# A change to a kernel

A Trainium2 kernel in Tile for eight cores. Each change is traced through the code before it is run; then its result is given, and at the end why.

## The inputs

From the reference program:

~~~python
kernel_name = 'mk_adaln_d1_jaxref_r8_7c9596'
~~~

The reference program's inputs, by name, type and shape, before any split over the cores:

~~~text
L0_attn_x: bfloat16 [4, 1024, 128]
L0_attn_W_q: bfloat16 [128, 128]
L0_attn_W_k: bfloat16 [128, 128]
L0_attn_W_v: bfloat16 [128, 128]
L0_attn_W_o: bfloat16 [128, 128]
L0_attn_gn_weight: bfloat16 [128]
L0_attn_gn_bias: bfloat16 [128]
L0_ffn_router_w: bfloat16 [8, 128]
L0_ffn_router_b: bfloat16 [8]
L0_ffn_w1: bfloat16 [8, 512, 128]
L0_ffn_b1: bfloat16 [8, 512]
L0_ffn_w2: bfloat16 [8, 128, 512]
L0_ffn_b2: bfloat16 [8, 128]
L0_ffn_ln_w: bfloat16 [128]
L0_ffn_ln_b: bfloat16 [128]
L0_c: bfloat16 [4, 128]
L0_wmod: bfloat16 [128, 768]
~~~

## The kernel

This version passes the check below. Lines that stand in the diff are not repeated here, as marked.

~~~python
import numpy as np
import ml_dtypes
import concourse.bass as bass
import concourse.tile as tile
from concourse import mybir
BF = mybir.dt.bfloat16
F32 = mybir.dt.float32
U32 = mybir.dt.uint32
ALU = mybir.AluOpType
ACT = mybir.ActivationFunctionType
ENG = mybir.EngineType
RG = [list(range(8))]
AX = ("core_a", "core_b", "hbm")
NH, DH, T = 16, 8, 512
def input_shard_spec():
    return {
        "L0_attn_x": (("core_a", "core_b"), "hbm", None),
        "L0_c": (("core_a", "core_b"), None),
        "L0_ffn_w1": (AX, None, None),
        "L0_ffn_w2": (AX, None, None),
    }
def _consts():
    gam = 1.0 - 2.0 ** (-5.0 - np.arange(NH, dtype=np.float64))
    gch = np.repeat(gam, DH)
    p = np.arange(128)
    i = np.arange(T)
    ident = np.eye(128)
    qtab = gch[:, None] ** i[None, :] / np.sqrt(DH)
    tok = (np.arange(4) * 128)[None, :, None] + p[:, None, None]
    vtab = gch[None, None, :] ** (-tok)
    mask = ((p % 64)[:, None] <= np.arange(64)[None, :]).astype(float)
    bd = (p[:, None] // 8 == p[None, :] // 8).astype(float)
    hm = ((p // 8) % 4)[:, None] == np.arange(4)[None, :]
    iota8 = np.broadcast_to(np.arange(8.0), (128, 8))
    zf = np.eye(128)
    zf[0, :] = -1.0
    zf[:, 0] = 0.0
    sel = np.zeros((128, 8, 128))
    sel[np.arange(8), np.arange(8), 0] = 1.0
    ca = np.concatenate([ident, mask, bd, iota8], 1).astype(ml_dtypes.bfloat16)
    cb = np.concatenate([qtab, vtab.reshape(128, 512)], 1).astype(ml_dtypes.bfloat16)
    bdg = bd * (gch**T)[:, None]
    cf = np.concatenate([bd / 16.0, bdg, hm.astype(float)], 1).astype(np.float32)
    cc = np.concatenate([zf, sel.reshape(128, 1024)], 1).astype(ml_dtypes.bfloat16)
    return ca, cb, cf, cc
def kernel(tc: tile.TileContext, ins: dict, outs: list) -> None:
    with tc.manual_schedule(
        engines={ENG.PE, ENG.DVE, ENG.Activation, ENG.Pool, ENG.SP}
    ):
        _body(tc, ins, outs)
def _body(tc, ins, outs):
    from contextlib import ExitStack
    nc = tc.nc
    x = ins["L0_attn_x"]
    out = outs[0]
    tabs = _consts()
    ca_d, cb_d, cf_d, cz_d = (
        nc.inline_tensor(t, name=f"tabs_{i}") for i, t in enumerate(tabs)
    )
    V, S_, PE, G = nc.vector, nc.scalar, nc.tensor, nc.gpsimd
    XAX = mybir.AxisListType.X
    with ExitStack() as es:
        pool = es.enter_context(tc.sbuf_pool(name="sb", bufs=1))
        work = es.enter_context(tc.sbuf_pool(name="wk", bufs=4))
        ps = es.enter_context(tc.psum_pool(name="ps", bufs=1))
        def sb(shape, dt, name):
            return pool.tile(shape, dt, name=name)
        def bank(b, shape, dt, name):
            return ps.tile(shape, dt, name=name, tag=f"bank{b}", bufs=1)
        w_mine = sb([128, 2, 512], BF, "w_mine")
        w1_all = sb([128, 8, 512], BF, "w1_all")
        w2_all = sb([128, 8, 512], BF, "w2_all")
        sx_mine = sb([128, 8], F32, "sx_mine")
        sx_all = sb([128, 18, 8], F32, "sx_all")
# ... lines 75 to 81 stand in the diff
        wn = sb([128, 4, 128], BF, "wn")
        cat = sb([128, 328], BF, "cat")
        cbt = sb([128, 1024], BF, "cbt")
        czt = sb([128, 1152], BF, "czt")
        cft = sb([128, 260], F32, "cft")
        rwn = sb([8, 128], BF, "rwn")
        c_col = sb([128, 1], BF, "c_col")
# ... lines 89 to 95 stand in the diff
        lnb = sb([128, 128], BF, "lnb")
        vz = sb([128, 4, 4, 128], BF, "vz")
        eps5 = sb([128, 1], F32, "eps5")
        eps12 = sb([128, 1], F32, "eps12")
        mhalf = sb([128, 2], F32, "mhalf")
        xn2 = sb([128, 4, 128], BF, "xn2")
        sink = sb([128, 1], F32, "sink")
        def col(ap):
            return ap.rearrange("o c -> c o")
        vpid = V.partition_id()
        pslot = V.snap((vpid & 6) + 9 - (vpid & 1) * 9)
        cc = es.enter_context(
            tc.collective(
# ... lines 109 to 117 stand in the diff
        sync = nc.sync
        sync.dma_start(out=x_own[:], in_=x[0].rearrange("(p n) c -> p n c", n=4))
        nc.scalar.dma_start(out=c_col[:], in_=col(ins["L0_c"][:, :]))
        sync.dma_start(out=cat[:], in_=ca_d[:, :])
        sync.dma_start(out=wmod[:], in_=ins["L0_wmod"][:, :])
        sync.dma_start(out=wn[:, 2, :], in_=ins["L0_attn_W_v"][:, :])
        sync.dma_start(out=wn[:, 1, :], in_=ins["L0_attn_W_k"][:, :])
        sync.dma_start(out=wn[:, 0, :], in_=ins["L0_attn_W_q"][:, :])
        sync.dma_start(
            out=w1n[:], in_=ins["L0_ffn_w1"][0].rearrange("(p f) h -> p f h", f=4)
        )
        G.dma_start(out=w2n[:], in_=ins["L0_ffn_w2"][0])
        G.dma_start(out=wn[:, 3, :], in_=ins["L0_attn_W_o"][:, :])
        G.dma_start(out=rwn[:], in_=ins["L0_ffn_router_w"][:, :])
        G.dma_start(out=gn_col[:, 0:1], in_=col(ins["L0_attn_gn_weight"][None, :]))
        G.dma_start(out=gn_col[:, 1:2], in_=col(ins["L0_attn_gn_bias"][None, :]))
        sync.dma_start(out=cbt[:], in_=cb_d[:, :])
        sync.dma_start(out=cft[:], in_=cf_d[:, :])
        sync.dma_start(out=czt[:], in_=cz_d[:, :])
        sync.dma_start(out=b1n[:], in_=ins["L0_ffn_b1"][:, :])
        sync.dma_start(
            out=lnw[:], in_=ins["L0_ffn_ln_w"][None, :].broadcast_to([128, 128])
        )
        sync.dma_start(
            out=lnb[:], in_=ins["L0_ffn_ln_b"][None, :].broadcast_to([128, 128])
# ... lines 143 to 152 stand in the diff
        gavg, bdg, hm = cft[:, 0:128], cft[:, 128:256], cft[:, 256:260]
        zf = czt[:, 0:128]
        def sel(e, k=8):
            return czt[0:k, 128 + 128 * e : 256 + 128 * e]
        wz = sb([128, 512], BF, "wz")
# ... lines 158 to 168 stand in the diff
        th = sb([128, 1], F32, "th")
        scf = sb([128, 1], F32, "scf")
        sc = sb([128, 2], BF, "sc")
        sc_rep = sb([128, 2, 128], BF, "sc_rep")
        st1 = sb([128, 4, 6], F32, "st1")
        mv1 = sb([128, 4, 2], F32, "mv1")
        rs1 = sb([128, 4], F32, "rs1")
        S_.activation(th[:], c_col[:], ACT.Tanh, scale=0.5)
        S_.activation(sink[:], sink[:], ACT.Sqrt)
        for n in range(3):
            V.bn_stats(st1[:, n, :], x_own[:, n, :])
        V.tensor_scalar(th[:], th[:], 0.5, 0.5, ALU.mult, ALU.add)
        V.bn_stats(st1[:, 3, :], x_own[:, 3, :])
        V.tensor_tensor(scf[:], th[:], c_col[:], ALU.mult)
        for n in range(2):
            V.bn_aggr(mv1[:, n, :], st1[:, n, :])
        V.tensor_copy(sc[:, 0:1], scf[:])
        for n in range(2, 4):
# ... lines 187 to 193 stand in the diff
        wt_ps = bank(0, [128, 384], BF, "wt_ps")
        w1_ps = bank(2, [128, 512], BF, "w1_ps")
        wT = sb([128, 384], BF, "wT")
        def mod_col(n, k):
            for j in range(2):
                PE.matmul(
                    mod_ps[:, n : n + 1], lhsT=wmod[:, k * 128 : (k + 1) * 128],
                    rhs=sc[:, j : j + 1], start=(j == 0), stop=(j == 1),
# ... lines 202 to 207 stand in the diff
        hT = sb([128, 512], BF, "hT")
        hTv = hT[:].rearrange("c (p n) -> c n p", n=4)
        V.reciprocal(rs1[:], rs1[:])
        xt = [bank(4 + h, [128, 2, 128], BF, f"xt{h}") for h in range(2)]
        for n in range(4):
            V.tensor_scalar(
                xn[:, n, :], x_own[:, n, :], mv1[:, n, 0:1], rs1[:, n : n + 1],
                ALU.subtract, ALU.mult,
            )
            PE.transpose(xt[n // 2][:, n % 2, :], xn[:, n, :], ident)
            if n == 0:
                V.tensor_copy(modc[:], mod_ps[:])
            if n == 1:
                V.tensor_scalar(modc[:, 1:4:2], modc[:, 1:4:2], 1.0, None, ALU.add)
        S_.copy(wT[:], wt_ps[:])
        S_.activation(hTv[:, 0:2, :], xt[0][:], ACT.Identity, bias=sa, scale=ca1)
# ... lines 224 to 233 stand in the diff
        k_ps = bank(7, [128, 4, 128], F32, "k_ps")
        for dst, o in ((v_ps, 256), (k_ps, 128)):
            for t in range(4):
                PE.matmul(
                    dst[:, t, :], lhsT=hT[:, t * 128 : (t + 1) * 128],
                    rhs=wT[:, o : o + 128], start=True, stop=True,
# ... lines 240 to 270 stand in the diff
            return bass.AP(
                tensor=zv.tensor, offset=zv.offset, ap=[list(zv.ap[0])] + mr + [[1, 8]]
            )
        for t in range(4):
            V.tensor_tensor(
                vz_view(t, 0, 128, "mr"),
                v_ps[:, t, :].rearrange("p (r m e) -> p m r e", r=4, m=4),
                vtab[:, t * 128 : (t + 1) * 128].rearrange(
                    "p (r m e) -> p m r e", r=4, m=4
                ),
                ALU.mult,
# ... lines 282 to 301 stand in the diff
        def scores(tp, r, b):
            sp = bank(b, [128, 512], F32, f"sc{tp}{r}")
            sc_ps[tp, r] = sp
            return sp
        def score_mm(tp, rs):
            for w in range(2):
                for r in rs:
                    for s in range(2):
                        c = 4 * tp + 2 * w + s
                        PE.matmul(
                            sc_ps[tp, r][64 * s : 64 * s + 64, w * 256 : w * 256 + 256],
                            lhsT=kT[32 * r : 32 * r + 32, c * 64 : c * 64 + 64],
                            rhs=qm[32 * r : 32 * r + 32, c, :, :],
                            start=True, stop=True,
                        )
        def score_copy(tp, r):
            S_.copy(Ar[:, 4 * tp + r, :], sc_ps[tp, r][:])
        def score_mask(tp, r, direct=False):
            src = sc_ps[tp, r][:] if direct else Ar[:, 4 * tp + r, :]
            V.tensor_tensor(
                A[r][:, 2 * tp : 2 * tp + 2].rearrange("p w m i -> p (w m) i"),
                src.rearrange("p (w i) -> p w i", i=64),
                mask[:, None, :].to_broadcast([128, 8, 64]),
# ... lines 325 to 331 stand in the diff
            PE.matmul(
                sts[c // 4][:, c % 4, :], lhsT=ktok[0:p1, t, :],
                rhs=vz_view(t, 0, p1, "rm"), start=start, stop=True,
                skip_group_check=True,
            )
        def states(c):
            for t in range(c // 2):
                st_mm(c, t, 128, c == 4 and t == 0)
            if c % 2:
                st_mm(c, c // 2, 64, False)
        for t in range(4):
            st_mm(0, t, 128, t == 0)
        for c in range(1, 4):
            states(c)
        V.tensor_tensor(stm[:], sts[0][:, 0, :], bdg, ALU.mult)
        V.tensor_reduce(
            sx_mine[:], stm[:].rearrange("p (h e) -> p e h", e=8), XAX, ALU.add
        )
        inc_x = cc.remote_dma_broadcast_einops(
            sx_all[:, 0:8, :], sx_mine[:], remote_sem=cc.sems[1],
# ... lines 352 to 392 stand in the diff
            bd.rearrange("p (h e) -> p h e", e=8),
# ... lines 394 to 404 stand in the diff
        wf = sb([128, 8, 512], BF, "wf")
        fb = {}
# ... lines 407 to 447 stand in the diff
        yT = sb([128, 512], BF, "yT")
        yTv = yT[:].rearrange("p (a t s i) -> p a s t i", a=2, s=2, i=64)
        for a, bs in enumerate(((5, 3), (6, 7))):
            for s in range(2):
                y[a, s] = bank(bs[s], [128, 2, 64], F32, f"y{a}{s}")
            values(2 * a)
            values(2 * a + 1)
            for s in range(2):
                PE.matmul(
                    y[a, s][:], lhsT=Sp[:], rhs=qv[:, a, s], start=False, stop=True,
                    skip_group_check=True,
                )
            for s in range(2):
                V.bn_stats(st2[:, 2 * a + s, :], y[a, s][:].rearrange("p t i -> p (t i)"))
                S_.copy(yTv[:, a, s], y[a, s][:])
# ... lines 463 to 471 stand in the diff
            ALU.mult, ALU.add,
        )
# ... lines 474 to 487 stand in the diff
            PE.matmul(
                gs[:], lhsT=gavg,
                rhs=st_all[:, bass.ds(pbase + k, 1), :].rearrange("p o f -> p (o f)"),
                start=(k == 0), stop=(k == 1),
            )
        gm = sb([128, 1], F32, "gm")
        nv = sb([128, 1], F32, "nv")
        rsg = sb([128, 1], F32, "rsg")
        V.tensor_copy(gm[:], gs[:, 0:1])
        V.scalar_tensor_tensor(nv[:], gm[:], gm[:], gs[:, 1:2], ALU.mult, ALU.subtract)
        S_.activation(rsg[:], nv[:], ACT.Sqrt, bias=eps5[:], scale=-1.0)
        V.reciprocal(rsg[:], rsg[:])
        ynT = sb([128, 512], BF, "ynT")
        V.tensor_scalar(ynT[:], yT[:], gm[:], rsg[:], ALU.subtract, ALU.mult)
        x2 = [bank(6 + h, [128, 2, 128], F32, f"x2_{h}") for h in range(2)]
        for h in range(2):
            PE.matmul(
                x2[h][:], lhsT=ident, rhs=x_own[:, 2 * h : 2 * h + 2, :],
                start=True, stop=False, skip_group_check=True,
            )
            PE.matmul(
# ... lines 509 to 514 stand in the diff
        PE.matmul(rr_ps[:, 128:136], lhsT=sel(0, 1), rhs=rb[:], start=False, stop=True)
        for n in range(4):
            PE.matmul(
                x2[n // 2][:, n % 2, :], lhsT=ynT[:, n::4], rhs=wog[:],
                start=False, stop=True, skip_group_check=True,
# ... lines 520 to 535 stand in the diff
        def ln2_apply(h):
            hs = slice(2 * h, 2 * h + 2)
            V.reciprocal(rs3[:, hs], rs3[:, hs])
            x2t = bank((5, 3)[h], [128, 2, 128], BF, f"x2t{h}")
            for n in (2 * h, 2 * h + 1):
                V.tensor_scalar(
                    xn2[:, n, 1:128], x2[h][:, n % 2, 1:128], mv3[:, n, 0:1],
# ... lines 543 to 579 stand in the diff
                        v[:], lhsT=g[:, f, w * 128 : (w + 1) * 128],
                        rhs=w2_all[:, e, f * 128 : (f + 1) * 128],
# ... lines 582 to 590 stand in the diff
                    )
                else:
                    V.scalar_tensor_tensor(
                        acc[:, n, :], vb[i, w][:], cw[:, n, e : e + 1], acc[:, n, :],
# ... lines 595 to 601 stand in the diff
        lg = bank(MISC, [128, 4, 8], F32, "lg")
        for n in range(4):
            PE.matmul(
                lg[:, n, :], lhsT=h2T[:, n, :], rhs=rrf[:, 128:136], start=True, stop=True
            )
        gs_.append(layer1(1))
        top = sb([128, 4, 8], F32, "top")
        tix = sb([128, 4, 8], U32, "tix")
        tif = sb([128, 4, 2], F32, "tif")
        dl = sb([128, 4, 1], F32, "dl")
        eq = sb([128, 2, 4, 8], F32, "eq")
        em = sb([128, 4, 8], F32, "em")
        ed = sb([128, 4, 8], F32, "ed")
        cwb = sb([128, 4, 8], BF, "cwb")
        for n in range(4):
            V.max(top[:, n, :], lg[:, n, :])
        V.tensor_tensor(dl[:], top[:, :, 0:1], top[:, :, 1:2], ALU.subtract)
        S_.activation(dl[:], dl[:], ACT.Tanh, scale=0.5)
        for n in range(4):
            V.max_index(tix[:, n, :], top[:, n, :], lg[:, n, :])
        V.tensor_copy(tif[:], tix[:, :, 0:2])
        for k in range(2):
            V.tensor_tensor(
                eq[:, k, :, :], iota8[:, None, :].to_broadcast([128, 4, 8]),
                tif[:, :, k : k + 1].to_broadcast([128, 4, 8]), ALU.is_equal,
            )
        V.tensor_tensor(ed[:], eq[:, 0], eq[:, 1], ALU.subtract)
        V.tensor_tensor(em[:], eq[:, 0], eq[:, 1], ALU.add)
        V.tensor_scalar(em[:], em[:], 0.5, None, ALU.mult)
        V.tensor_tensor(ed[:], ed[:], dl[:].to_broadcast([128, 4, 8]), ALU.mult)
        V.scalar_tensor_tensor(cw[:], ed[:], 0.5, em[:], ALU.mult, ALU.add)
        V.tensor_copy(cwb[:], cw[:])
        cc.wait_inc(cc.sems[2], inc_w2, acquire=[w2_all[:]])
        cwT = sb([8, 512], BF, "cwT")
        def cw_transpose():
            cwT_ps = bank(MISC, [8, 512], BF, "cwT_ps")
# ... lines 638 to 647 stand in the diff
                )
                PE.matmul(
                    i_ps[:, w, :], lhsT=cwT[:, n * 128 : (n + 1) * 128], rhs=b2n[:],
# ... lines 651 to 721 stand in the diff
~~~

## The check

Each version is built for the chip and then run in the instruction-level simulator with its race detector on. The run must end, and the outputs must be finite and agree with the reference within bounds. A version can fail by a data race, a semaphore race, a deadlock, NaN or inf, wrong values, a read of memory that it has not written, or a refusal by the build. The simulator fills memory that was never written with NaN and refuses most reads of bytes that still belong to an earlier tile. Tile gives a tile its slot at its first write; tiles of one tag take their slots in the order in which the code first writes them, while other ready work may be reordered; a deadlock over slots is found when the kernel is built.

## Change 1, to the kernel above

~~~diff
--- before.py
+++ after.py
@@ -75,7 +75,7 @@
         st_mine = sb([128, 2], F32, "st_mine")
         st_all = sb([128, 8, 2], F32, "st_all")
         o_mine = sb([128, 4, 128], BF, "o_mine")
-        o_all = [sb([128, 8, 256], BF, f"o_all{h}") for h in range(2)]
+        o_all = [sb([128, 8, k * 128], BF, f"o_all{k}{j}") for j, k in enumerate((2, 1, 1))]
         x_own = sb([128, 4, 128], BF, "x_own")
         w1n = sb([128, 4, 128], BF, "w1n")
         w2n = sb([128, 512], BF, "w2n")
@@ -89,7 +89,7 @@
         gn_col = sb([128, 2], BF, "gn_col")
         wmod = sb([128, 768], BF, "wmod")
         b1n = sb([8, 512], BF, "b1n")
-        b1p = sb([128, 4, 512], BF, "b1p")
+        b1p = sb([128, 3, 512], BF, "b1p")
         b2n = sb([8, 128], BF, "b2n")
         rb = sb([1, 8], BF, "rb")
         lnw = sb([128, 128], BF, "lnw")
@@ -109,9 +109,9 @@
                 replica_groups=RG,
                 shared_outs=[
                     w1_all[:], w2_all[:], sx_all[:, 0:8, :], st_all[:],
-                    o_all[0][:], o_all[1][:],
+                    o_all[0][:], o_all[1][:], o_all[2][:],
                 ],
-                sems=6,
+                sems=7,
             )
         )
         es.enter_context(nc.allow_non_contiguous_dma(reason="columns of 128"))
@@ -143,10 +143,6 @@
         )
         sync.dma_start(out=b2n[:], in_=ins["L0_ffn_b2"][:, :])
         sync.dma_start(out=rb[:], in_=ins["L0_ffn_router_b"][None, :])
-        G.memset(b1p[:], 0.0)
-        sync.dma_start(
-            out=b1p[0:1, :, :], in_=ins["L0_ffn_b1"][None, 4:8, :]
-        )
         ident, mask = cat[:, 0:128], cat[:, 128:192]
         bd, iota8 = cat[:, 192:320], cat[:, 320:328]
         qtab, vtab = cbt[:, 0:512], cbt[:, 512:1024]
@@ -158,11 +154,11 @@
         V.memset(wz[:], 0.0)
         V.memset(eps5[:], 1e-5)
         V.memset(sink[:], 0.0)
-        V.memset(vz[:], 0.0)
         V.memset(sx_all[:, 8:18, :], 0.0)
         V.memset(eps12[:], 1e-12)
         V.memset(mhalf[:], -0.5)
         V.memset(xn2[:, :, 0:1], 1.0)
+        G.memset(vz[:], 0.0)
         warm = bank(6, [128, 512], F32, "warm")
         for _ in range(6):
             PE.matmul(warm[:], lhsT=wz[:, 0:128], rhs=wz[:], start=True, stop=True)
@@ -187,7 +183,7 @@
             V.bn_aggr(mv1[:, n, :], st1[:, n, :])
         V.tensor_tensor(sc[:, 1:2], scf[:], sc[:, 0:1], ALU.subtract)
         S_.activation(rs1[:], mv1[:, :, 1], ACT.Sqrt, bias=eps5[:])
-        G.tensor_copy(sc_rep[:], sc[:, :, None].to_broadcast([128, 2, 128]))
+        V.tensor_copy(sc_rep[:], sc[:, :, None].to_broadcast([128, 2, 128]))
         mod_ps = bank(1, [128, 4], F32, "mod_ps")
         modc = sb([128, 4], F32, "modc")
         sa, ca1, sbm, cb1 = (modc[:, k : k + 1] for k in range(4))
@@ -202,6 +198,16 @@
                 )
         for n, k in enumerate((0, 1, 3, 4)):
             mod_col(n, k)
+        g_ps = bank(7, [128, 256], F32, "g_ps")
+        for n, k in enumerate((2, 5)):
+            for j in range(2):
+                PE.matmul(
+                    g_ps[:, n * 128 : (n + 1) * 128], lhsT=sc_rep[:, j, :],
+                    rhs=wmod[:, k * 128 : (k + 1) * 128], start=(j == 0), stop=(j == 1),
+                )
+        gsb = sb([128, 256], F32, "gsb")
+        owr = sb([128, 136], BF, "owr")
+        S_.copy(gsb[:], g_ps[:])
         for k in (2, 1, 0):
             PE.transpose(wt_ps[:, k * 128 : (k + 1) * 128], wn[:, k, :], ident)
         xn = sb([128, 4, 128], BF, "xn")
@@ -224,10 +230,26 @@
         V.tensor_scalar(hTv[:, 2:4, :], xt[1][:], ca1, sa, ALU.mult, ALU.add)
         for f in range(4):
             PE.transpose(w1_ps[:, f * 128 : (f + 1) * 128], w1n[:, f, :], ident)
+        o_ps = bank(3, [128, 136], BF, "o_ps")
+        PE.transpose(o_ps[:, 0:128], wn[:, 3, :], ident)
+        PE.transpose(o_ps[:, 128:136], rwn[:], ident[0:8, 0:8])
         S_.copy(w_mine[:, 0, :], w1_ps[:])
+        S_.copy(owr[:], o_ps[:])
+        gab = sb([128, 256], F32, "gab")
+        gsg = sb([128, 256], F32, "gsg")
+        ga, gb = gab[:, 0:128], gab[:, 128:256]
+        wo = sb([128, 128], BF, "wo")
+        wog = sb([128, 128], BF, "wog")
+        gnf = sb([128, 2], F32, "gnf")
+        gnb_rep = sb([128, 128], BF, "gnb_rep")
+        G.tensor_scalar(gab[:], gsb[:], -0.25, None, ALU.min)
         inc_w1 = cc.remote_dma_broadcast_einops(
             w1_all[:], w_mine[:, 0, :], remote_sem=cc.sems[0], repeat="R p f -> S p R f"
         )
+        G.tensor_scalar(gsg[:], gsb[:], 0.25, -0.25, ALU.max, ALU.add)
+        G.tensor_tensor(gab[:], gab[:], gsg[:], ALU.add)
+        G.tensor_scalar(gsg[:], gsb[:], 0.0, 0.5, ALU.is_ge, ALU.mult)
+        G.tensor_copy(gnf[:], gn_col[:])
         q_ps = bank(0, [128, 512], F32, "q_ps")
         kT_ps = bank(4, [128, 512], F32, "kT_ps")
         v_ps = bank(6, [128, 4, 128], F32, "v_ps")
@@ -240,31 +262,14 @@
                 )
         PE.matmul(q_ps[:], lhsT=wT[:, 0:128], rhs=hT[:], start=True, stop=True)
         PE.matmul(kT_ps[:], lhsT=wT[:, 128:256], rhs=hT[:], start=True, stop=True)
-        g_ps = bank(1, [128, 256], F32, "g_ps")
-        for n, k in enumerate((2, 5)):
-            for j in range(2):
-                PE.matmul(
-                    g_ps[:, n * 128 : (n + 1) * 128], lhsT=sc_rep[:, j, :],
-                    rhs=wmod[:, k * 128 : (k + 1) * 128], start=(j == 0), stop=(j == 1),
-                )
-        o_ps = bank(5, [128, 136], BF, "o_ps")
-        PE.transpose(o_ps[:, 0:128], wn[:, 3, :], ident)
-        PE.transpose(o_ps[:, 128:136], rwn[:], ident[0:8, 0:8])
-        w2_ps = bank(3, [128, 512], BF, "w2_ps")
-        for f in range(4):
-            PE.transpose(w2_ps[:, f * 128 : (f + 1) * 128], w2n[:, f::4], ident)
         qT = sb([128, 512], BF, "qT")
         kT = sb([128, 512], BF, "kT")
         ktok = sb([128, 4, 128], BF, "ktok")
-        gsb = sb([128, 256], F32, "gsb")
-        owr = sb([128, 136], BF, "owr")
         M = sb([128, 128], BF, "M")
         qm = sb([128, 8, 4, 64], BF, "qm")
         qTv = qT[:].rearrange("p (c i) -> p c i", i=64)
         S_.copy(ktok[:], k_ps[:])
-        S_.copy(gsb[:], g_ps[:])
         S_.copy(kT[:], kT_ps[:])
-        S_.copy(owr[:], o_ps[:])
         def vz_view(t, p0, p1, order):
             zv = vz[p0:p1, t, :, :].rearrange("p m f -> p (m f)")
             mr = [[136, 4], [32, 4]] if order == "mr" else [[32, 4], [136, 4]]
@@ -282,20 +287,8 @@
             )
         V.tensor_tensor(qT[:], q_ps[:], qtab, ALU.mult)
         S_.mul(qm[:, :, 3, :], qTv, hm[:, 3:4])
-        S_.copy(w_mine[:, 1, :], w2_ps[:])
         for m in range(3):
             V.tensor_scalar(qm[:, :, m, :], qTv, hm[:, m : m + 1], None, ALU.mult)
-        gab = sb([128, 256], F32, "gab")
-        gsg = sb([128, 256], F32, "gsg")
-        ga, gb = gab[:, 0:128], gab[:, 128:256]
-        wo = sb([128, 128], BF, "wo")
-        wog = sb([128, 128], BF, "wog")
-        gnf = sb([128, 2], F32, "gnf")
-        gnb_rep = sb([128, 128], BF, "gnb_rep")
-        G.tensor_copy(gnf[:], gn_col[:])
-        G.tensor_copy(gnb_rep[:], gn_col[:, 1:2].to_broadcast([128, 128]))
-        G.tensor_scalar(gsg[:], gsb[:], 0.25, -0.25, ALU.max, ALU.add)
-        G.tensor_scalar(gab[:], gsb[:], -0.25, None, ALU.min)
         A = [sb([128, 4, 4, 64], BF, f"a{r}") for r in range(4)]
         Ar = sb([128, 8, 512], BF, "Ar")
         sc_ps = {}
@@ -325,7 +318,6 @@
                 ALU.mult,
             )
         S = sb([128, 8, 128], BF, "S")
-        Sr = sb([128, 8, 128], BF, "Sr")
         stm = sb([128, 128], F32, "stm")
         sts = [bank(6, [128, 4, 128], F32, "stA"), bank(7, [128, 4, 128], F32, "stB")]
         def st_mm(c, t, p1, start):
@@ -352,41 +344,35 @@
             repeat="R p f -> S p R f",
         )
         G.tensor_tensor(gab[:], gab[:], gsg[:], ALU.add)
-        G.tensor_scalar(gsg[:], gsb[:], 0.0, 0.5, ALU.is_ge, ALU.mult)
-        G.tensor_tensor(gab[:], gab[:], gsg[:], ALU.add)
         G.tensor_tensor(wo[:], owr[:, 0:128], ga, ALU.mult)
         G.tensor_scalar(wog[:], wo[:], gnf[:, 0:1], None, ALU.mult)
-        inc_w2 = cc.remote_dma_broadcast_einops(
-            w2_all[:], w_mine[:, 1, :], remote_sem=cc.sems[2], repeat="R p f -> S p R f"
+        G.tensor_copy(gnb_rep[:], gn_col[:, 1:2].to_broadcast([128, 128]))
+        bdc = bd[:, None, :]
+        V.tensor_tensor(
+            S[:, 1:4, :], sts[0][:, 1:4, :], bdc.to_broadcast([128, 3, 128]), ALU.mult
         )
         for r, b in zip(range(4), (2, 1, 5, 3)):
             scores(0, r, b)
         score_mm(0, (0, 1, 2, 3))
-        S_.copy(Sr[:, 1:4, :], sts[0][:, 1:4, :])
+        scores(1, 0, 0)
+        scores(1, 1, 4)
+        score_mm(1, (0, 1))
         score_mask(0, 0, direct=True)
         for r in range(1, 4):
             score_copy(0, r)
         for c in range(4, 8):
             states(c)
-        scores(1, 0, 0)
-        scores(1, 1, 4)
-        score_mm(1, (0, 1))
         scores(1, 2, 2)
         scores(1, 3, 1)
         score_mm(1, (2, 3))
-        score_copy(1, 0)
-        S_.copy(Sr[:, 4:8, :], sts[1][:])
+        for r in range(4):
+            score_copy(1, r)
         for r in range(1, 4):
-            score_copy(1, r)
-        score_mask(0, 1)
+            score_mask(0, r)
         V.tensor_tensor(
-            S[:, 1:4, :], Sr[:, 1:4, :], bd[:, None, :].to_broadcast([128, 3, 128]),
-            ALU.mult,
-        )
-        score_mask(0, 2)
-        score_mask(0, 3)
+            S[:, 4:8, :], sts[1][:], bdc.to_broadcast([128, 4, 128]), ALU.mult
+        )
         Sp = sb([128, 128], BF, "Sp")
-        score_mask(1, 0)
         cc.wait_inc(cc.sems[1], inc_x, acquire=[sx_all[:, 0:8, :]])
         V.tensor_tensor(
             Sp[:].rearrange("p (h e) -> p h e", e=8),
@@ -394,11 +380,7 @@
             sx_all[:, bass.ds(pslot, 1), :].to_broadcast([128, 16, 8]),
             ALU.mult,
         )
-        V.tensor_tensor(
-            S[:, 4:8, :], Sr[:, 4:8, :], bd[:, None, :].to_broadcast([128, 4, 128]),
-            ALU.mult,
-        )
-        for r in range(1, 4):
+        for r in range(4):
             score_mask(1, r)
         S_.mul(M[:], zf, cb1)
         S_.copy(M[:, 0:1], sbm)
@@ -407,41 +389,43 @@
         def fold_mm(e, b):
             u = bank(b, [128, 512], F32, f"fold{e}")
             fb[e] = u
-            PE.matmul(u[:], lhsT=M[:], rhs=w1_all[:, e, :], start=True, stop=e >= 4)
-            if e < 4:
+            PE.matmul(u[:], lhsT=M[:], rhs=w1_all[:, e, :], start=True, stop=e >= 5)
+            if e < 5:
                 PE.matmul(
                     u[:].rearrange("p (f q) -> p f q", f=4), lhsT=sel(e),
                     rhs=b1n[:].rearrange("e (q f) -> e f q", f=4),
                     start=False, stop=True,
                 )
         def fold_out(e):
-            if e < 4:
+            if e < 5:
                 S_.copy(wf[:, e, :], fb[e][:])
             else:
                 V.tensor_tensor(
                     wf[:, e, :].rearrange("p (f q) -> p f q", f=4),
                     fb[e][:].rearrange("p (f q) -> p f q", f=4),
-                    b1p[:, e - 4, :].rearrange("p (q f) -> p f q", f=4),
+                    b1p[:, e - 5, :].rearrange("p (q f) -> p f q", f=4),
                     ALU.add,
                 )
         y = {}
         def values(t):
+            u = t % 2
             for s in range(2):
-                yt, u = y[t // 2, s], t % 2
                 c = 2 * t + s
-                cs = slice(c * 64, c * 64 + 64)
                 if c > 0:
                     PE.matmul(
-                        yt[:, u, :], lhsT=S[:, c, :], rhs=qT[:, cs],
+                        y[t // 2, s][:, u, :], lhsT=S[:, c, :],
+                        rhs=qT[:, c * 64 : c * 64 + 64],
                         start=(u == 0), stop=False, skip_group_check=True,
                     )
-                for m in range(4):
+            for m in range(4):
+                for s in range(2):
                     for r in range(4):
                         PE.matmul(
-                            yt[32 * r : 32 * r + 32, u, :],
+                            y[t // 2, s][32 * r : 32 * r + 32, u, :],
                             lhsT=vz[64 * s : 64 * s + 64, t, m, 32 * r : 32 * r + 32],
                             rhs=A[r][64 * s : 64 * s + 64, t, m, :],
-                            start=(c == 0 and m == 0), stop=False, skip_group_check=True,
+                            start=(t == 0 and s == 0 and m == 0), stop=False,
+                            skip_group_check=True,
                         )
         qv = qT[:].rearrange("p (a t s i) -> p a s t i", a=2, s=2, i=64)
         st2 = sb([128, 4, 6], F32, "st2")
@@ -463,9 +447,7 @@
             if a == 0:
                 cc.wait_inc(cc.sems[0], inc_w1, acquire=[w1_all[:]])
                 fold_mm(0, 0)
-                fold_mm(1, 4)
-                tpid = PE.partition_id()
-                pbase = PE.snap(tpid & 6)
+                fold_out(0)
         V.bn_aggr(st_mine[:], st2[:].rearrange("p s f -> p (s f)"))
         V.scalar_tensor_tensor(
             st_mine[:, 1:2], st_mine[:, 0:1], st_mine[:, 0:1], st_mine[:, 1:2],
@@ -474,14 +456,23 @@
         inc_s = cc.remote_dma_broadcast_einops(
             st_all[:], st_mine[:], remote_sem=cc.sems[3], repeat="R p f -> S p R f"
         )
-        fold_out(0)
-        fold_out(1)
         lwg = sb([128, 128], F32, "lwg")
         lbg = sb([128, 128], F32, "lbg")
+        fold_mm(1, 4)
+        w2_ps = bank(1, [128, 512], BF, "w2_ps")
+        for f in range(4):
+            PE.transpose(w2_ps[:, f * 128 : (f + 1) * 128], w2n[:, f::4], ident)
+        tpid = PE.partition_id()
+        pbase = PE.snap(tpid & 6)
+        fold_out(1)
+        S_.copy(w_mine[:, 1, :], w2_ps[:])
+        inc_w2 = cc.remote_dma_broadcast_einops(
+            w2_all[:], w_mine[:, 1, :], remote_sem=cc.sems[2], repeat="R p f -> S p R f"
+        )
         G.tensor_tensor(lwg[:], lnw[:], gb, ALU.mult)
         G.tensor_tensor(lbg[:], lnb[:], gb, ALU.mult)
-        fold_mm(2, 2)
-        fold_out(2)
+        G.memset(b1p[:], 0.0)
+        sync.dma_start(out=b1p[0:1, :, :], in_=ins["L0_ffn_b1"][None, 5:8, :])
         cc.wait_inc(cc.sems[3], inc_s, acquire=[st_all[:]])
         gs = bank(5, [128, 2], F32, "gs")
         for k in range(2):
@@ -509,6 +500,7 @@
                 x2[h][:], lhsT=gnb_rep[:], rhs=wo[:, None, :].to_broadcast([128, 2, 128]),
                 start=False, stop=False, skip_group_check=True,
             )
+        fold_mm(2, 2)
         rr_ps = bank(3, [128, 136], F32, "rr_ps")
         PE.matmul(rr_ps[:, 0:128], lhsT=M[:], rhs=ident, start=True, stop=True)
         PE.matmul(rr_ps[:, 128:136], lhsT=M[:], rhs=owr[:, 128:136], start=True, stop=False)
@@ -520,16 +512,19 @@
             )
         rrf = sb([128, 136], BF, "rrf")
         S_.copy(rrf[:], rr_ps[:])
-        fold_mm(3, 1)
+        fold_out(2)
+        fold_mm(3, 0)
+        fold_mm(4, 4)
         st3 = sb([128, 4, 6], F32, "st3")
         mv3 = sb([128, 4, 2], F32, "mv3")
         rs3 = sb([128, 4], F32, "rs3")
         h2T = sb([128, 4, 128], BF, "h2T")
         x2b = sb([128, 4, 128], F32, "x2b")
         def ln2_stats(h):
-            hs = slice(2 * h, 2 * h + 2)
             for n in (2 * h, 2 * h + 1):
                 V.bn_stats(st3[:, n, :], x2[h][:, n % 2, :])
+        def ln2_aggr(h):
+            hs = slice(2 * h, 2 * h + 2)
             for n in (2 * h, 2 * h + 1):
                 V.bn_aggr(mv3[:, n, :], st3[:, n, :])
             S_.activation(rs3[:, hs], mv3[:, hs, 1], ACT.Sqrt, bias=eps5[:])
@@ -543,37 +538,53 @@
                     rs3[:, n : n + 1], ALU.subtract, ALU.mult,
                 )
                 PE.transpose(x2t[:, n % 2, :], xn2[:, n, :], ident)
-            S_.copy(x2b[:, hs, :], x2[h][:])
-            V.tensor_copy(h2T[:, hs, :], x2t[:])
+            return x2t
+        def ln2_out(h, x2t):
+            V.tensor_copy(h2T[:, 2 * h : 2 * h + 2, :], x2t[:])
+        def x2_out(h):
+            S_.copy(x2b[:, 2 * h : 2 * h + 2, :], x2[h][:])
         ln2_stats(0)
+        ln2_aggr(0)
         ln2_stats(1)
+        x2t0 = ln2_apply(0)
+        ln2_aggr(1)
+        ln2_out(0, x2t0)
+        fold_out(3)
         S_.activation(sink[:], sink[:], ACT.Gelu)
-        fold_out(3)
-        ln2_apply(0)
+        fold_out(4)
         acc = sb([128, 4, 128], F32, "acc")
         cw = sb([128, 4, 8], F32, "cw")
         ring = (0, 4, 2, 1, 6)
         vbank = (5, 7)
         MISC = 3
-        order = [(h, e) for h in range(2) for e in range(8)]
+        groups = ((0, 1), (2,), (3,))
+        order = [(q, e) for q in range(3) for e in range(8)]
+        NS = len(order)
+        ring = (1, 2, 0, 4, 6)
+        slot = [0]
+        vbank = (5, 7)
+        MISC = 3
         def layer1(i):
-            h, e = order[i]
-            g = work.tile([128, 4, 256], BF, name="g", tag="g")
-            for k in range(2):
-                u = bank(ring[(2 * i + k) % 5], [128, 2, 256], F32, f"u{h}_{e}_{k}")
-                for j in range(2):
-                    f = 2 * k + j
+            q, e = order[i]
+            ns = groups[q]
+            k = len(ns)
+            g = work.tile([128, 4, 128 * k], BF, name="g", tag=f"g{k}")
+            for j in range(k):
+                u = bank(ring[slot[0] % 5], [128, 4 // k, 128 * k], F32, f"u{q}_{e}_{j}")
+                slot[0] += 1
+                fs = range(4 // k * j, 4 // k * (j + 1))
+                for f in fs:
                     PE.matmul(
-                        u[:, j, :], lhsT=wf[:, e, f * 128 : (f + 1) * 128],
-                        rhs=h2T[:, 2 * h : 2 * h + 2, :], start=True, stop=True,
+                        u[:, f - fs[0], :], lhsT=wf[:, e, f * 128 : (f + 1) * 128],
+                        rhs=h2T[:, ns[0] : ns[-1] + 1, :], start=True, stop=True,
                     )
-                S_.activation(g[:, 2 * k : 2 * k + 2, :], u[:], ACT.Gelu)
+                S_.activation(g[:, fs[0] : fs[-1] + 1, :], u[:], ACT.Gelu)
             return g
         vb = {}
         def layer2(i, g):
-            h, e = order[i]
-            for w in range(2):
-                v = bank(vbank[w], [128, 128], F32, f"v{h}_{e}_{w}")
+            q, e = order[i]
+            for w, n in enumerate(groups[q]):
+                v = bank(vbank[(i if q else w) % 2], [128, 128], F32, f"v{q}_{e}_{w}")
                 vb[i, w] = v
                 for f in range(4):
                     PE.matmul(
@@ -582,9 +593,8 @@
                         start=(f == 0), stop=(f == 3),
                     )
         def combine(i):
-            h, e = order[i]
-            for w in range(2):
-                n = 2 * h + w
+            q, e = order[i]
+            for w, n in enumerate(groups[q]):
                 if e == 0:
                     V.tensor_scalar(
                         acc[:, n, :], vb[i, w][:], cw[:, n, 0:1], None, ALU.mult
@@ -595,7 +605,9 @@
                         ALU.mult, ALU.add,
                     )
         gs_ = [layer1(0)]
-        ln2_apply(1)
+        x2_out(0)
+        ln2_out(1, ln2_apply(1))
+        x2_out(1)
         G.tensor_tensor(
             x2b[:], x2b[:], lbg[:, None, :].to_broadcast([128, 4, 128]), ALU.add
         )
@@ -638,10 +650,10 @@
             for n in range(4):
                 PE.transpose(cwT_ps[:, n * 128 : (n + 1) * 128], cwb[:, n, :], ident)
             V.tensor_copy(cwT[:], cwT_ps[:])
-        def residual(h):
-            i_ps = bank(MISC, [128, 2, 128], F32, f"i_ps{h}")
-            for w in range(2):
-                n = 2 * h + w
+        def residual(q):
+            ns = groups[q]
+            i_ps = bank(MISC, [128, len(ns), 128], F32, f"i_ps{q}")
+            for w, n in enumerate(ns):
                 PE.matmul(
                     i_ps[:, w, :], lhsT=h2T[:, n, :], rhs=rrf[:, 0:128],
                     start=True, stop=False,
@@ -651,71 +663,72 @@
                     start=False, stop=True,
                 )
             return i_ps
-        def add_residual(h, i_ps):
-            V.tensor_tensor(
-                acc[:, 2 * h : 2 * h + 2, :], acc[:, 2 * h : 2 * h + 2, :], i_ps[:],
-                ALU.add,
-            )
+        def add_residual(q, i_ps):
+            a = acc[:, groups[q][0] : groups[q][-1] + 1, :]
+            V.tensor_tensor(a, a, i_ps[:], ALU.add)
         st4 = sb([128, 4, 6], F32, "st4")
         mv4 = sb([128, 4, 2], F32, "mv4")
         rs4 = sb([128, 4], F32, "rs4")
         z = sb([128, 4, 128], F32, "z")
-        def finish_half(h):
-            hs = slice(2 * h, 2 * h + 2)
-            for n in (2 * h, 2 * h + 1):
+        def finish(q):
+            ns = groups[q]
+            hs = slice(ns[0], ns[-1] + 1)
+            for n in ns:
                 V.bn_stats(st4[:, n, :], acc[:, n, :])
-            for n in (2 * h, 2 * h + 1):
+            for n in ns:
                 V.bn_aggr(mv4[:, n, :], st4[:, n, :])
-            if h == 0:
+            if q < 2:
                 G.tensor_scalar(rs4[:, hs], mv4[:, hs, 1], 1e-12, None, ALU.add)
-                G.tensor_tensor(rs4[:, hs], rs4[:, hs], mhalf[:], ALU.pow)
+                G.tensor_tensor(rs4[:, hs], rs4[:, hs], mhalf[:, 0 : len(ns)], ALU.pow)
             else:
                 S_.activation(rs4[:, hs], mv4[:, hs, 1], ACT.Sqrt, bias=eps12[:])
-            for n in (2 * h, 2 * h + 1):
+            for n in ns:
                 V.scalar_tensor_tensor(
                     z[:, n, :], acc[:, n, :], mv4[:, n, 0:1], lwg[:],
                     ALU.subtract, ALU.mult,
                 )
-            if h == 1:
+            if q == 2:
                 V.reciprocal(rs4[:, hs], rs4[:, hs])
-        def send_half(h):
-            hs = slice(2 * h, 2 * h + 2)
-            for n in (2 * h, 2 * h + 1):
+        def send(q):
+            ns = groups[q]
+            for n in ns:
                 V.scalar_tensor_tensor(
                     o_mine[:, n, :], z[:, n, :], rs4[:, n : n + 1], x2b[:, n, :],
                     ALU.mult, ALU.add,
                 )
             return cc.remote_dma_broadcast_einops(
-                o_all[h][:], o_mine[:, hs, :].rearrange("p n c -> p (n c)"),
-                remote_sem=cc.sems[4 + h], repeat="R p f -> S p R f",
-            )
-        def store_half(h, inc):
-            cc.wait_inc(cc.sems[4 + h], inc, acquire=[o_all[h][:]])
-            dst = out[:, :, :].flatten().rearrange(
-                "(r p h f) -> p r h f", r=8, p=128, h=2
-            )
-            sync.dma_start(out=dst[:, :, h, :], in_=o_all[h][:])
-        inc0 = None
-        for i in range(16):
-            h, e = order[i]
+                o_all[q][:], o_mine[:, ns[0] : ns[-1] + 1, :].rearrange("p n c -> p (n c)"),
+                remote_sem=cc.sems[4 + q], repeat="R p f -> S p R f",
+            )
+        def store(q, inc):
+            cc.wait_inc(cc.sems[4 + q], inc, acquire=[o_all[q][:]])
+            dst = out[:, :, :].flatten().rearrange("(r p n f) -> p r n f", r=8, p=128, n=4)
+            ns = groups[q]
+            sync.dma_start(
+                out=dst[:, :, ns[0] : ns[-1] + 1, :],
+                in_=o_all[q][:].rearrange("p r (n f) -> p r n f", f=128),
+            )
+        incs = {}
+        for i in range(NS):
+            q, e = order[i]
             layer2(i, gs_[i])
-            if i < 4:
-                fold_mm(4 + i, MISC)
-                fold_out(4 + i)
-            if i == 4:
+            if i < 3:
+                fold_mm(5 + i, MISC)
+            if i == 3:
                 cw_transpose()
-            if i in (6, 9):
-                i_ps = residual(h)
+            if (q, e) in ((0, 6), (1, 4), (2, 4)):
+                i_ps = residual(q)
             combine(i)
-            if i in (6, 9):
-                add_residual(h, i_ps)
-            if i == 7:
-                finish_half(0)
-            if i == 9:
-                inc0 = send_half(0)
-            if i + 2 < 16:
+            if i < 3:
+                fold_out(5 + i)
+            if (q, e) in ((0, 6), (1, 4), (2, 4)):
+                add_residual(q, i_ps)
+            if e == 7:
+                finish(q)
+            if e == 3 and q > 0:
+                incs[q - 1] = send(q - 1)
+            if i + 2 < NS:
                 gs_.append(layer1(i + 2))
-        finish_half(1)
-        inc1 = send_half(1)
-        store_half(0, inc0)
-        store_half(1, inc1)
+        incs[2] = send(2)
+        for q in range(3):
+            store(q, incs[q])
~~~

### Trace

1. Hunks in order.
 - `o_all`: three tiles of widths 256, 128, 128. `b1p`: 3 rows. `sems=7`, six shared_outs become seven.
 - `b1p` memset and load leave the head; `vz` memset goes from V to G; `sc_rep` copy from G to V.
 - `g_ps` goes from bank 1 to bank 7 and earlier; `o_ps` from bank 5 to bank 3 and earlier; `w2_ps` from bank 3 to bank 1 and much later, with `inc_w2`.
 - G's gate arithmetic moves ahead; `gnb_rep` is made after `wog`.
 - `Sr` goes; `S` is made straight from `sts`. Score tiles (1,0), (1,1) come earlier.
 - Folds: five by PE bias, three by V. `values` loops m outside s.
 - ln2 is split into stats, aggr, apply, out. The tail runs groups (0,1), (2,), (3,), ring (1,2,0,4,6), tags g2/g1, 24 steps.

2. Gate arithmetic. Does gab still get all three terms? min first; then `gsg` = max - 0.25; `G.tensor_tensor(gab[:], gab[:], gsg[:], ALU.add)`; then `gsg` = (g>=0)*0.5. The context line after the `inc_x` send adds it once, and the two removed lines are the old second pair. `wo` and `wog` follow it on G, and `gb` is read by `lwg` later still. The sum is the same. `gsb` is SBUF, so G reads no PSUM.

3. `vz` on G: V writes the diagonal blocks later through `vz_view`. Both touch tile `vz`, so Tile orders memset before V. `sc_rep` is written by V before the `g_ps` matmuls that read it in code. All its bytes come from `sc`, both columns written just above on V.

4. Early banks. Bank 7: `g_ps`, then `k_ps`, stB, y11, `x2[1]`, v. `S_.copy(gsb[:], g_ps[:])` stands before the `wT` copy on Act, and PE reaches `k_ps` only after the xt work, so no engine waits on something behind itself. Both column groups of `g_ps` finish one before the other starts, so the second start clears bits over a finished sum only. Bank 3: `o_ps` (read by the `owr` copy), sc(0,3), y01, `rr_ps`, x2t1, `lg`. Bank 1: `mod_ps`, sc(0,1), sc(1,3), `w2_ps`, ring. Bank 5 now begins with xt[1], then sc(0,2).

5. Scores. Bank 0 for sc(1,0) needs `q_ps` read by V's `qT` product; bank 4 for sc(1,1) needs the `kT` copy. Both stand earlier. sc(1,2) on bank 2 needs `score_mask(0, 0, direct=True)`; V reaches it after the `S[:, 1:4]` product, which needs states 1 to 3, already before it on PE. sc(1,3) on bank 1 needs `score_copy(0, 1)`. Act then does copies (1,0) to (1,3), writing Ar rows 4 to 7, and the masks read rows 1 to 3 and 4 to 7. Row 0 is never written and never read.

6. `S` product: one PSUM operand (`sts`), one SBUF (`bdc`), on V: legal, since V may take one tensor input from PSUM. Rows 1 to 3 and 4 to 7 are written; `values` reads c = 1..7. Each is written before its first read in code.

7. `values` with m outside s. Could a start wipe a partial sum? t=0: the s=1 S-matmul has start (u=0) on y[0,1]. Then m=0, s=0 starts on y[0,0], once for each of four 32-row quadrants; s=1 does not start. t=1: S-matmuls for c=2,3 do not start; their u=1 columns have clear bits from the first starts, so they overwrite, as the Trainium skill's PSUM page says of a matmul without first_mm. t=2: c=4,5 start on the new pair; t=3 as t=1. Can two row tiles meet in a bank, now that s alternates between partitions 0-63 and 64-127? y[a,0] and y[a,1] are banks 5/3 and 6/7, so the alternating row tiles write different banks. That clears the suspicion.

8. Folds. `start=True, stop=e >= 5` agrees with `if e < 5`, and `sel(4)` is inside eight. V adds `b1p[:, e - 5, :]`, rows 0..2, holding b1 rows 5:8. Is `b1p` complete before fold 5? G memset, then the sync DMA overlaps partition 0, so Tile makes it wait; V's add waits for both. Row 0 is where `sel` puts the bias, so the two routes agree.
 Banks: fold0 bank 0 after sc(1,0); fold1 bank 4 after sc(1,1); fold2 bank 2 after sc(1,2); fold3 bank 0 after `fold_out(0)`; fold4 bank 4 after `fold_out(1)`. Every earlier reader is an Act copy earlier on Act's queue.

9. `inc_w2`. The send now follows `inc_s` but stands before `cc.wait_inc(cc.sems[3], ...)`, so no core must receive st before it sends w2. `w_mine[:, 1, :]` is copied from `w2_ps` first. Its wait on sems[2] stays before layer 2. Each broadcast has its own semaphore: 0 to 3, and 4+q = 4, 5, 6 of seven. No two share one.

10. ln2. V: stats 0, aggr 0, stats 1, apply 0, aggr 1, out 0. x2t0 in bank 5 follows `gs`, already read through `gm` and `nv`. h2T rows 0,1 are written before `layer1(0)`. x2t1 in bank 3 follows `rrf`'s copy. `x2_out(0)` and `x2_out(1)` fill both halves of `x2b` before G adds `lbg`.

11. Ring. layer1(0): banks 1, 2 (after `w2_ps`, fold2). layer1(1): 0, 4 (after fold3, fold4). layer1(2), at i=0: 6, 1; bank 6 was `x2[0]`, last read by `x2_out(0)`, which stands ahead on Act. layer1(8) at i=6 takes one bank: [128,4,128] F32 is 2048 bytes, one bank. Layer 2 uses 5 and 7, MISC is 3, so the sets are disjoint. Bank 7's `x2[1]` is read by `x2_out(1)` before the loop. wf rows 5, 6, 7 are written at i=0, 1, 2 and read by layer1 issued at i=3, 4, 5. Three g tiles are live at most, against four slots; g1 adds 4 KiB while `Sr` and a `b1p` row give back 3 KiB.

12. Loop. i=0: bank 3 takes fold5 after `lg`'s V readers; V combines, then adds. i=3: `cwT_ps` follows fold7. i=6: residual 0; combine 6; add. i=7: last combine, `finish(0)`. i=11: send 0. i=12: residual 1 into token group 2 only. i=19: send 1. i=20: residual 2. i=23: finish, then send 2. `mhalf[:, 0 : len(ns)]` is 2 then 1 wide, as is `rs4[:, hs]`. At q=2 Act takes Sqrt after all Gelus, and V's reciprocal precedes the send.

13. Store: element order r, p, n, f with n=4, f=128; token p*4+n matches the load of `x_own`. Ranges 0:2, 2:3, 3:4 cover the output once, and each tile is acquired on its own wait.

14. Nothing is left open in the printed lines. The riskiest new access is the accumulation in `values` across alternating s; `y[a, s] = bank(bs[s], ...)` with the unchanged start condition closes it. The engines behind the collective's sends and waits are not shown, which leaves a small doubt. The forecast is that the version will pass.

Verdict before the run: it passes the check (chance of passing: 84 in 100).

### Result

The version passed the check.

## Why change 1 passed

A near version deadlocked:

~~~text
concourse.bass_interp.DeadlockException: Deadlock detected!
Tile g_835 (needed by I-839, InstActivation from kernel.py::581) is waiting for a slot of tag 'g2' of pool 'wk' (bufs=4); all of that tag's slots are held by g_766, g_790, g_799, g_826.
Tile u0_6_1_870 (needed by I-871, InstMatmult from kernel.py::577) is waiting for a slot of tag 'bank4' of pool 'ps' (bufs=1); all of that tag's slots are held by u0_5_0_836.
If the tiles on a line above must be live at the same time, raise bufs= for their tag or give some of them another tag.
[cut]
~~~

From that version to this one:

~~~diff
--- before.py
+++ after.py
@@ -730,5 +730,4 @@
             if i + 2 < NS:
                 gs_.append(layer1(i + 2))
-                gs_.append(layer1(i + 2))
         incs[2] = send(2)
         for q in range(3):
~~~

One place that breaks easily is the pipeline between `layer1` and `layer2`. `g2` has four slots, `ring` five banks, and each group-0 call takes one `g2` tile and two banks. `gs_.append(layer1(i + 2))`, once per trip, leaves at most two g tiles live, and one between `layer2(i, gs_[i])` and the append. A new tile reuses the slot of g(i-2), whose `layer2` is already ahead on the PE.

The near version appended twice per trip, while each trip released one tile. Counted by hand, ten g tiles exist after trip i=3 and `layer2` has used four. The tenth, `g_835`, is the second layer1(5). It needs a slot; the four held ones go to list entries 5 to 8, and the first is freed only by `layer2(5, ...)`. The PE must first run both layer1(6) calls. The last half, `u0_6_1_870`, wants bank 4, held by `u0_5_0_836`, whose Gelu must write `g_835`. That closes the cycle, and the message names both ends. It was found while building, so no program resulted. The rule comes from the code and the message: when a tag has more unreleased tiles than `bufs`, the build deadlocks if, in the order that `manual_schedule` fixes on an engine, the instruction that frees a slot stands behind work that needs the stalled writer. After trip i=2 five tiles were already unused, and that wait still resolved, because `layer2(3, ...)` came next on the PE.

The trace in hindsight. The forecast was right. Step 11 decided it: "Three g tiles are live at most, against four slots", with ring banks 1, 2, then 0, 4, then 6, 1. Recounted, only two g tiles are live at once, since `layer2(i, ...)` precedes layer1(i+2) on the PE, so three is a safe overcount; the banks hold, as do the 2048 bytes, the 4 KiB against 3 KiB, and the wf rows of trips 0 to 2. Step 14 named the `values` accumulation as the riskiest access; the near run points instead at the g slots, which step 11 had closed. The doubt over sends and waits was guessed from unprinted code; the simulator pass settles it for the check, and a chip run is not shown.

To carry over. When a change rewrites a software pipeline's producer, count tiles produced and released per trip and the live maximum against the tag's `bufs`. Then check whether the releasing instruction stands behind a producer that needs a bank held by the stalled consumer.
